# A change to a kernel

A Trainium2 kernel in Tile for eight cores. Each change is traced through the code before it is run; then its result is given, and at the end why.

## The inputs

From the reference program:

~~~python
kernel_name = 'mk_adj_preln_d2_adj_r2_6ce142'
_drawn_inputs = setup_float32
def setup_float32(seed: int=0):
    np.random.seed(seed)
    _w = jnp.asarray
    def _rec_inputs():
        import jax
        import jax.numpy as jnp
        _gk = jax.random.key(0)
        x = -0.0002928 + 1 * jax.random.normal(jax.random.fold_in(_gk, 1), (4096, 256), jnp.float32)
        _w = (1.0 + jnp.arange(4096, dtype=jnp.float32)) ** (-0.5)
        _w = _w / _w.mean()
        _pij = jnp.clip(0.000488281 * _w[:, None] * _w[None, :], 0.0, 1.0)
        _a = jax.random.uniform(jax.random.fold_in(_gk, 2), (4096, 4096)) < _pij
        _af = _a.astype(jnp.float32)
        adj = _af
        return (x, adj)
    x, adj = _rec_inputs()
    def _L0_gnn_setup():
        import jax, jax.numpy as jnp
        import numpy as np
        N = 4096
        D_IN = 256
        HEADS = 8
        DPH = 256 // HEADS
        EDGE_P = 0.01
        key = jax.random.key(0)
        k1, k2, k3 = jax.random.split(key, 3)
        H = jax.random.normal(k1, (N, D_IN), dtype=jnp.float32)
        adj = (jax.random.uniform(k2, (N, N)) < EDGE_P).astype(jnp.float32)
        limit = float(np.sqrt(6.0 / (D_IN + DPH)))
        W = jax.random.uniform(k3, (HEADS, D_IN, DPH), jnp.float32, -limit, limit)
        b = jnp.zeros((HEADS, DPH), jnp.float32)
        return {'H': H, 'adj': adj, 'W': W, 'b': b}
    _L0_gnn_all = _L0_gnn_setup()
    _L0_gnn_in = {k: v for k, v in _L0_gnn_all.items() if k in ('W', 'b')}
    del _L0_gnn_all
    def _L1_gnn_setup():
        import jax, jax.numpy as jnp
        import numpy as np
        N = 4096
        DIN = 256
        DOUT = 256
        key = jax.random.key(0)
        k1, k2, k3 = jax.random.split(key, 3)
        H_in = jax.random.normal(k1, (N, DIN), dtype=jnp.float32)
        u = jax.random.uniform(k2, (N, N), dtype=jnp.float32)
        upper = (u < 0.005).astype(jnp.float32)
        upper = jnp.triu(upper, k=1)
        A = upper + upper.T
        limit = np.sqrt(6.0 / (DIN + DOUT)).astype(np.float32)
        W = jax.random.uniform(k3, (DIN, DOUT), dtype=jnp.float32, minval=-limit, maxval=limit)
        return {'H_in': H_in, 'A': A, 'W': W}
    _L1_gnn_all = _L1_gnn_setup()
    _L1_gnn_in = {k: v for k, v in _L1_gnn_all.items() if k in ('W',)}
    del _L1_gnn_all
    return {'x': x, 'adj': adj, 'L0_gnn_W': _L0_gnn_in['W'], 'L0_gnn_b': _L0_gnn_in['b'], 'L1_gnn_W': _L1_gnn_in['W']}
def setup_float32(seed=0):
    import zlib
    import numpy as np
    out = dict(_drawn_inputs(seed))
    spreads = {'L0_gnn_b': (0.0, 0.1)}
    factors = {}
    for name, (base, spread) in spreads.items():
        noise = np.random.default_rng([zlib.crc32(name.encode()), seed]).standard_normal(out[name].shape)
        drawn = base * np.exp(spread * noise) if base else spread * noise
        out[name] = jnp.asarray(drawn.astype(out[name].dtype))
    for name, factor in factors.items():
        out[name] = (out[name] * factor).astype(out[name].dtype)
    return out
def setup_inputs():
    return {k: jnp.asarray(v).astype(jnp.bfloat16) for k, v in setup_float32(0).items()}
~~~

## The kernel

This version passes the check below.

~~~python
from concourse import bass, mybir
from concourse.libnrt import get_dma_mask_from_physical, logical_to_physical_core_id
from concourse.replica_groups import PhysicalAddress
from concourse.masks import make_identity
AF = mybir.ActivationFunctionType
ALU = mybir.AluOpType
ET = mybir.EngineType
ALL = ("core_a", "core_b", "hbm")
NT = 4
NC = 16
D = 256
HW = 272
def input_shard_spec():
    return {"x": (ALL, None), "adj": (ALL, None)}
def kernel(tc, ins, outs):
    nc = tc.nc
    bf = mybir.dt.bfloat16
    f32 = mybir.dt.float32
    x, adj = ins["x"], ins["adj"]
    W0, b0, W1 = ins["L0_gnn_W"], ins["L0_gnn_b"], ins["L1_gnn_W"]
    out = outs[0]
    groups = [list(range(8))]
    with (
        tc.sbuf_pool(name="sb", bufs=1) as sb,
        tc.sbuf_pool(name="wk", bufs=2) as wk,
        tc.psum_pool(name="tp", bufs=2) as tpp,
        tc.psum_pool(name="mm", bufs=2) as mmp,
        tc.psum_pool(name="l1", bufs=1) as l1p,
    ):
        xo = [sb.tile([128, D], bf, name=f"xo{t}") for t in range(NT)]
        an = [sb.tile([128, 4, 1024], bf, name=f"an{t}") for t in range(NT)]
        H = [sb.tile([128, 8, HW], bf, name=f"H{t}") for t in range(NT)]
        G = [sb.tile([128, 8, D], bf, name=f"G{t}") for t in range(NT)]
        O = [sb.tile([128, 8, D], bf, name=f"O{t}") for t in range(NT)]
        zz = sb.tile([128, D], bf, name="zz")
        adjT = [sb.tile([128, NC, 128], f32, name=f"adjT{t}") for t in range(NT)]
        x1 = [sb.tile([128, D], f32, name=f"x1_{t}") for t in range(NT)]
        xb = [sb.tile([128, D], f32, name=f"xb{t}") for t in range(NT)]
        g = [sb.tile([128, D], bf, name=f"g_{t}") for t in range(NT)]
        dinv = [sb.tile([128, 1], f32, name=f"dinv{t}") for t in range(NT)]
        w0 = sb.tile([128, 2, 8, 32], bf, name="w0")
        w1 = sb.tile([128, 2, D], bf, name="w1")
        bb = sb.tile([128, D], bf, name="bb")
        eps = sb.tile([128, 1], f32, name="eps")
        warm = sb.tile([128, 1], f32, name="warm")
        idb = sb.tile([128, 128], bf, name="idb")
        w0v = w0[:].rearrange("k c h e -> k c (h e)")
        def load_x(t):
            nc.sync.dma_start(out=xo[t][:], in_=x[t * 128 : (t + 1) * 128, :])
        def load_adj(t, q):
            r0 = t * 128 + q * 32
            return nc.sync.dma_start(
                out=an[t][:, q], in_=adj[r0 : r0 + 32, :].rearrange("i (p m) -> p i m", p=4)
            )
        def after(load, done):
            tc.add_manual_dep(
                load.ins,
                done.ins.name,
                mybir.DependencyInfo(mybir.DependencyClass.Sync, mybir.DependencyReason.DATA),
                reason="the broadcast takes the queue first",
            )
        def flip(t, q):
            src = an[t][:, q].bitcast(f32).rearrange("k (b t j c) -> k t c b j", b=2, t=4, j=16)
            nc.vector.transpose(out=adjT[t][:, :, 32 * q : 32 * q + 32], in_=src)
        def lhs(t, s):
            return adjT[t][:, s // 2].bitcast(bf).rearrange("k (n e) -> k n e", e=2)[:, :, s % 2]
        with (
            tc.collective(
                replica_groups=groups,
                shared_outs=[h[:, :, :D] for h in H] + [a[:] for a in G + O],
                sems=13,
            ) as cc,
            tc.manual_schedule(
                engines={ET.PE, ET.DVE, ET.Activation, ET.Pool, ET.SP}
            ),
        ):
            nsem = [0]
            def gather(dst, src, pattern="R (j s) f -> S (R j) s f", sizes={"j": 16}):
                sem = cc.sems[nsem[0]]
                nsem[0] += 1
                inc = cc.remote_dma_broadcast_einops(dst, src, remote_sem=sem, repeat=pattern, sizes=sizes)
                cc.wait_inc(sem, inc, acquire=[dst])
            def collect(dst, o):
                sem = cc.sems[nsem[0]]
                nsem[0] += 1
                for arm in tc.SwitchCoreId([ET.Pool], n=128):
                    rank = arm.logical % 8
                    root = logical_to_physical_core_id(arm.logical - rank, arm.node_id_4)
                    pa = PhysicalAddress.from_phys(root, node_id=arm.node_id_4)
                    cc.remote_dma(
                        dst[:, rank],
                        o[:],
                        remote_sem=sem,
                        pid=pa.pnc,
                        routing_id=pa.rid,
                        dma_engine_mask=get_dma_mask_from_physical(int(arm) % 128, root),
                    )
                    if rank == 0:
                        total = 0
                        for r in range(8):
                            peer = logical_to_physical_core_id(arm.logical + r, arm.node_id_4)
                            total += get_dma_mask_from_physical(peer, root).bit_count()
                        cc.wait_inc(sem, total, acquire=[dst[:]])
            nc.gpsimd.memset(zz[:], 0.0)
            nc.vector.memset(eps[:], 1e-5)
            nc.scalar.activation(out=warm[:], in_=eps[:], func=AF.Abs_reciprocal_sqrt)
            load_x(0)
            load_adj(0, 0)
            load_adj(0, 1)
            load_x(1)
            load_adj(0, 2)
            load_adj(0, 3)
            load_x(2)
            load_x(3)
            for t in range(NT):
                nc.gpsimd.memset(O[t][:], 0.0)
            for t in range(NT):
                nc.gpsimd.memset(H[t][:, :, D : D + 1], 1.0)
            make_identity(nc, idb[:])
            st0 = [sb.tile([128, 6], f32, name=f"st0_{t}") for t in range(NT)]
            mv0 = [sb.tile([128, 2], f32, name=f"mv0_{t}") for t in range(NT)]
            sc0 = [sb.tile([128, 1], f32, name=f"sc0_{t}") for t in range(NT)]
            hc = [sb.tile([128, D], f32, name=f"hc{t}") for t in range(NT)]
            hn = [sb.tile([128, D], bf, name=f"hn{t}") for t in range(NT)]
            def rsqrt(dst, src, bias):
                nc.scalar.activation(out=dst[:], in_=src, func=AF.Abs_reciprocal_sqrt, bias=bias)
            def norm(t):
                nc.vector.bn_stats(out=st0[t][:], in_=xo[t][:])
                nc.vector.bn_aggr(out=mv0[t][:], in_=st0[t][:])
                nc.vector.tensor_scalar(
                    out=hc[t][:], in0=xo[t][:], scalar1=mv0[t][:, 0:1], scalar2=0.0, op0=ALU.subtract, op1=ALU.max
                )
                rsqrt(sc0[t], mv0[t][:, 1:2], eps[:])
                done = nc.vector.tensor_scalar(
                    out=hn[t][:], in0=hc[t][:], scalar1=sc0[t][:], scalar2=None, op0=ALU.mult
                )
                gather(H[t][:, :, :D], hn[t][:])
                return done
            norm(0)
            flip(0, 0)
            flip(0, 1)
            done = norm(1)
            after(load_adj(1, 0), done)
            for q in range(1, 4):
                load_adj(1, q)
            flip(0, 2)
            flip(0, 3)
            norm(2)
            done = norm(3)
            load = nc.sync.dma_start(out=bb[:], in_=b0[:, :].flatten().partition_broadcast(128))
            after(load, done)
            load_adj(2, 0)
            for q in range(1, 4):
                load_adj(2, q)
            for c in range(2):
                nc.sync.dma_start(
                    out=w0[:, c], in_=W0[:, c * 128 : (c + 1) * 128, :].rearrange("h k e -> k h e")
                )
            for q in range(4):
                load_adj(3, q)
            nc.sync.dma_start(out=w1[:], in_=W1[:, :].rearrange("(c k) d -> k c d", c=2))
            for t in range(NT):
                nc.gpsimd.tensor_tensor(out=xb[t][:], in0=xo[t][:], in1=bb[:], op=ALU.add)
            for q in range(4):
                flip(1, q)
            for q in range(4):
                flip(2, q)
            later = []
            count = [0]
            def run_due():
                while later and later[0][0] <= count[0]:
                    later.pop(0)[1]()
            def step(fn):
                fn()
                count[0] += 1
                run_due()
            def at(delay, fn):
                later.append((count[0] + delay, fn))
                later.sort(key=lambda e: e[0])
            acc0 = {}
            acc1 = [l1p.tile([128, 512], f32, name=f"acc1_{t}") for t in range(NT)]
            def keep_warm(n):
                for _ in range(n):
                    nc.tensor.matmul(acc1[3][:, :D], zz[:, :128], zz[:], start=True, stop=True)
            def unit0(t, k, first, last):
                if first:
                    acc0[t] = mmp.tile([128, 512], f32, tag="mm", name=f"acc0_{t}")
                for s in range(8):
                    step(
                        lambda: nc.tensor.matmul(
                            acc0[t][:, : D + 1], lhs(t, 8 * k + s), H[k][:, s, : D + 1],
                            start=(first and s == 0), stop=(last and s == 7),
                        )
                    )
            def end0(t, d):
                acc = acc0[t]
                ah = wk.tile([128, D], bf, name="ah")
                mv = wk.tile([128, 2], f32, name="mv")
                st = wk.tile([128, 6], f32, name="st")
                sc = wk.tile([128, 1], f32, name="sc")
                ahT = wk.tile([128, 2, 128], bf, name="ahT")
                h1 = wk.tile([128, D], bf, name="h1")
                h1T = wk.tile([128, 2, 128], bf, name="h1T")
                nc.scalar.copy(out=ah[:], in_=acc[:, :D])
                rsqrt(dinv[t], acc[:, D : D + 1], 1.0)
                def turn(src, dst):
                    p = tpp.tile([128, 2, 128], bf, tag="tp", name="turn")
                    for c in range(2):
                        nc.tensor.transpose(p[:, c], src[:, c * 128 : (c + 1) * 128], idb[:])
                    nc.scalar.copy(out=dst[:], in_=p[:])
                def m1():
                    up = tpp.tile([128, D], f32, tag="tp", name="up")
                    for c in range(2):
                        nc.tensor.matmul(up[:], ahT[:, c], w0v[:, c], start=c == 0, stop=c == 1)
                    nc.vector.tensor_tensor(out=x1[t][:], in0=up[:], in1=xb[t][:], op=ALU.add)
                    nc.vector.bn_stats(out=st[:], in_=x1[t][:])
                    nc.vector.bn_aggr(out=mv[:], in_=st[:])
                    nc.vector.tensor_scalar(
                        out=h1[:], in0=x1[t][:], scalar1=mv[:, 0:1], scalar2=0.0, op0=ALU.subtract, op1=ALU.max
                    )
                    rsqrt(sc, mv[:, 1:2], eps[:])
                    nc.vector.tensor_tensor(out=sc[:], in0=sc[:], in1=dinv[t][:], op=ALU.mult)
                def m2():
                    gp = tpp.tile([128, D], f32, tag="tp", name="gp")
                    for c in range(2):
                        nc.tensor.matmul(gp[:], h1T[:, c], w1[:, c], start=c == 0, stop=c == 1)
                    nc.vector.tensor_scalar(
                        out=g[t][:], in0=gp[:], scalar1=sc[:], scalar2=None, op0=ALU.mult
                    )
                    gather(G[t][:], g[t][:])
                at(d[0], lambda: turn(ah, ahT))
                at(d[1], m1)
                at(d[2], lambda: turn(h1, h1T))
                at(d[3], m2)
            def unit1(t, k, c0=0, c1=D):
                for s in range(8):
                    step(
                        lambda: nc.tensor.matmul(
                            acc1[t][:, c0:c1], lhs(t, 8 * k + s), G[k][:, s, c0:c1],
                            start=(k == 0 and s == 0), stop=False,
                        )
                    )
            def end1(t, dst, c0=0, c1=D):
                w = c1 - c0
                nc.tensor.matmul(acc1[t][:, c0:c1], idb[:], g[t][:, c0:c1], start=False, stop=True)
                y = wk.tile([128, w], f32, name="y")
                o = sb.tile([128, w], bf, name=f"o{t}_{c0}")
                nc.scalar.activation(out=y[:], in_=acc1[t][:, c0:c1], func=AF.Relu, scale=dinv[t][:])
                nc.vector.tensor_tensor(out=o[:], in0=y[:], in1=x1[t][:, c0:c1], op=ALU.add)
                collect(dst, o)
                ov = out[:, :].rearrange("(r t p) d -> t p r d", r=8, t=4)[t]
                nc.sync.dma_start(out=ov, in_=dst[:])
            keep_warm(30)
            unit0(0, 0, True, False)
            unit0(0, 1, False, False)
            keep_warm(12)
            unit0(1, 0, True, False)
            unit0(1, 1, False, False)
            unit0(0, 2, False, False)
            unit0(1, 2, False, False)
            unit0(0, 3, False, True)
            end0(0, (8, 14, 30, 35))
            unit0(1, 3, False, True)
            end0(1, (8, 28, 52, 58))
            for q in range(4):
                at(8 + q, lambda q=q: flip(3, q))
            for k in range(4):
                unit0(2, k, k == 0, k == 3)
            end0(2, (5, 10, 31, 37))
            for k in range(4):
                unit0(3, k, k == 0, k == 3)
            end0(3, (5, 10, 27, 33))
            for k in range(2):
                for t in range(3):
                    unit1(t, k)
            for t in range(2):
                unit1(t, 2)
            for t in range(2):
                unit1(t, 3)
                end1(t, O[t])
            unit1(2, 2)
            unit1(2, 3)
            end1(2, O[2])
            for k in range(4):
                unit1(3, k)
            end1(3, O[3])
~~~

## The check

Each version is built for the chip and then run in the instruction-level simulator with its race detector on. The run must end, and the outputs must be finite and agree with the reference within bounds. A version can fail by a data race, a semaphore race, a deadlock, NaN or inf, wrong values, a read of memory that it has not written, or a refusal by the build. The simulator fills memory that was never written with NaN and refuses most reads of bytes that still belong to an earlier tile. Tile gives a tile its slot at its first write; tiles of one tag take their slots in the order in which the code first writes them, while other ready work may be reordered; a deadlock over slots is found when the kernel is built.

## Change 1, to the kernel above

~~~diff
--- before.py
+++ after.py
@@ -1,7 +1,7 @@
 from concourse import bass, mybir
 from concourse.libnrt import get_dma_mask_from_physical, logical_to_physical_core_id
+from concourse.masks import make_identity
 from concourse.replica_groups import PhysicalAddress
-from concourse.masks import make_identity
 AF = mybir.ActivationFunctionType
 ALU = mybir.AluOpType
 ET = mybir.EngineType
@@ -19,20 +19,17 @@
     x, adj = ins["x"], ins["adj"]
     W0, b0, W1 = ins["L0_gnn_W"], ins["L0_gnn_b"], ins["L1_gnn_W"]
     out = outs[0]
-    groups = [list(range(8))]
     with (
         tc.sbuf_pool(name="sb", bufs=1) as sb,
         tc.sbuf_pool(name="wk", bufs=2) as wk,
-        tc.psum_pool(name="tp", bufs=2) as tpp,
-        tc.psum_pool(name="mm", bufs=2) as mmp,
-        tc.psum_pool(name="l1", bufs=1) as l1p,
+        tc.psum_pool(name="mm", bufs=1) as mmp,
+        tc.psum_pool(name="tp", bufs=4) as tpp,
     ):
         xo = [sb.tile([128, D], bf, name=f"xo{t}") for t in range(NT)]
-        an = [sb.tile([128, 4, 1024], bf, name=f"an{t}") for t in range(NT)]
+        an = [[sb.tile([128, 4, 512], bf, name=f"an{t}_{h}") for h in range(2)] for t in range(NT)]
         H = [sb.tile([128, 8, HW], bf, name=f"H{t}") for t in range(NT)]
         G = [sb.tile([128, 8, D], bf, name=f"G{t}") for t in range(NT)]
         O = [sb.tile([128, 8, D], bf, name=f"O{t}") for t in range(NT)]
-        zz = sb.tile([128, D], bf, name="zz")
         adjT = [sb.tile([128, NC, 128], f32, name=f"adjT{t}") for t in range(NT)]
         x1 = [sb.tile([128, D], f32, name=f"x1_{t}") for t in range(NT)]
         xb = [sb.tile([128, D], f32, name=f"xb{t}") for t in range(NT)]
@@ -44,43 +41,43 @@
         eps = sb.tile([128, 1], f32, name="eps")
         warm = sb.tile([128, 1], f32, name="warm")
         idb = sb.tile([128, 128], bf, name="idb")
+        zz = sb.tile([128, D], bf, name="zz")
         w0v = w0[:].rearrange("k c h e -> k c (h e)")
+        acc0 = [mmp.tile([128, 512], f32, name=f"acc0_{t}") for t in range(NT)]
+        acc1 = [a[:, :D] for a in acc0]
         def load_x(t):
             nc.sync.dma_start(out=xo[t][:], in_=x[t * 128 : (t + 1) * 128, :])
-        def load_adj(t, q):
-            r0 = t * 128 + q * 32
-            return nc.sync.dma_start(
-                out=an[t][:, q], in_=adj[r0 : r0 + 32, :].rearrange("i (p m) -> p i m", p=4)
-            )
-        def after(load, done):
-            tc.add_manual_dep(
-                load.ins,
-                done.ins.name,
-                mybir.DependencyInfo(mybir.DependencyClass.Sync, mybir.DependencyReason.DATA),
-                reason="the broadcast takes the queue first",
-            )
-        def flip(t, q):
-            src = an[t][:, q].bitcast(f32).rearrange("k (b t j c) -> k t c b j", b=2, t=4, j=16)
-            nc.vector.transpose(out=adjT[t][:, :, 32 * q : 32 * q + 32], in_=src)
+        def load_adj(t, h):
+            rows = adj[t * 128 : (t + 1) * 128, :].rearrange("r (p b h m) -> p h r b m", p=4, b=2, h=2)
+            for p in range(4):
+                nc.sync.dma_start(
+                    out=an[t][h][32 * p : 32 * p + 32].rearrange("i q (b m) -> i (q b) m", b=2), in_=rows[p, h]
+                )
+        def flip(t, h, q):
+            src = an[t][h][:, q].bitcast(f32).rearrange("k (b t j c) -> k t c b j", b=2, t=2, j=16)
+            nc.vector.transpose(out=adjT[t][:, 8 * h : 8 * h + 8, q::4], in_=src)
+        def flips(t, h):
+            for q in range(4):
+                flip(t, h, q)
         def lhs(t, s):
             return adjT[t][:, s // 2].bitcast(bf).rearrange("k (n e) -> k n e", e=2)[:, :, s % 2]
         with (
             tc.collective(
-                replica_groups=groups,
+                replica_groups=[list(range(8))],
                 shared_outs=[h[:, :, :D] for h in H] + [a[:] for a in G + O],
-                sems=13,
+                sems=12,
             ) as cc,
-            tc.manual_schedule(
-                engines={ET.PE, ET.DVE, ET.Activation, ET.Pool, ET.SP}
-            ),
+            tc.manual_schedule(engines={ET.PE, ET.DVE, ET.Activation, ET.Pool, ET.SP}),
         ):
             nsem = [0]
-            def gather(dst, src, pattern="R (j s) f -> S (R j) s f", sizes={"j": 16}):
+            def gather(dst, src):
                 sem = cc.sems[nsem[0]]
                 nsem[0] += 1
-                inc = cc.remote_dma_broadcast_einops(dst, src, remote_sem=sem, repeat=pattern, sizes=sizes)
+                inc = cc.remote_dma_broadcast_einops(
+                    dst, src, remote_sem=sem, repeat="R (j s) f -> S (R j) s f", sizes={"j": 16}
+                )
                 cc.wait_inc(sem, inc, acquire=[dst])
-            def collect(dst, o):
+            def collect(dst, src):
                 sem = cc.sems[nsem[0]]
                 nsem[0] += 1
                 for arm in tc.SwitchCoreId([ET.Pool], n=128):
@@ -89,7 +86,7 @@
                     pa = PhysicalAddress.from_phys(root, node_id=arm.node_id_4)
                     cc.remote_dma(
                         dst[:, rank],
-                        o[:],
+                        src[:],
                         remote_sem=sem,
                         pid=pa.pnc,
                         routing_id=pa.rid,
@@ -101,29 +98,51 @@
                             peer = logical_to_physical_core_id(arm.logical + r, arm.node_id_4)
                             total += get_dma_mask_from_physical(peer, root).bit_count()
                         cc.wait_inc(sem, total, acquire=[dst[:]])
+            def rsqrt(dst, src, bias):
+                nc.scalar.activation(out=dst[:], in_=src, func=AF.Abs_reciprocal_sqrt, bias=bias)
+            def turn(src, dst):
+                p = tpp.tile([128, 2, 128], bf, tag="tp", name="turn")
+                for c in range(2):
+                    nc.tensor.transpose(p[:, c], src[:, c * 128 : (c + 1) * 128], idb[:])
+                nc.scalar.copy(out=dst[:], in_=p[:])
+            def times(lT, w):
+                p = tpp.tile([128, D], f32, tag="tp", name="prod")
+                for c in range(2):
+                    nc.tensor.matmul(p[:], lT[:, c], w[:, c], start=c == 0, stop=c == 1)
+                return p
+            def keep_warm(n):
+                for _ in range(n):
+                    nc.tensor.matmul(acc1[3], zz[:, :128], zz[:], start=True, stop=True)
             nc.gpsimd.memset(zz[:], 0.0)
             nc.vector.memset(eps[:], 1e-5)
             nc.scalar.activation(out=warm[:], in_=eps[:], func=AF.Abs_reciprocal_sqrt)
             load_x(0)
+            for c in range(2):
+                nc.sync.dma_start(
+                    out=w0[:, c], in_=W0[:, c * 128 : (c + 1) * 128, :].rearrange("h k e -> k h e")
+                )
             load_adj(0, 0)
-            load_adj(0, 1)
             load_x(1)
-            load_adj(0, 2)
-            load_adj(0, 3)
+            load_adj(1, 0)
             load_x(2)
             load_x(3)
-            for t in range(NT):
-                nc.gpsimd.memset(O[t][:], 0.0)
+            load_adj(2, 0)
+            load_adj(3, 0)
+            load_adj(0, 1)
+            nc.sync.dma_start(out=bb[:], in_=b0[:, :].flatten().partition_broadcast(128))
+            load_adj(1, 1)
+            load_adj(2, 1)
+            nc.sync.dma_start(out=w1[:], in_=W1[:, :].rearrange("(c k) d -> k c d", c=2))
+            load_adj(3, 1)
+            make_identity(nc, idb[:])
             for t in range(NT):
                 nc.gpsimd.memset(H[t][:, :, D : D + 1], 1.0)
-            make_identity(nc, idb[:])
             st0 = [sb.tile([128, 6], f32, name=f"st0_{t}") for t in range(NT)]
             mv0 = [sb.tile([128, 2], f32, name=f"mv0_{t}") for t in range(NT)]
             sc0 = [sb.tile([128, 1], f32, name=f"sc0_{t}") for t in range(NT)]
-            hc = [sb.tile([128, D], f32, name=f"hc{t}") for t in range(NT)]
-            hn = [sb.tile([128, D], bf, name=f"hn{t}") for t in range(NT)]
-            def rsqrt(dst, src, bias):
-                nc.scalar.activation(out=dst[:], in_=src, func=AF.Abs_reciprocal_sqrt, bias=bias)
+            hc = [sb.tile([128, D], bf, name=f"hc{t}") for t in range(NT)]
+            hT = [sb.tile([128, 2, 128], bf, name=f"hT{t}") for t in range(NT)]
+            hw = [sb.tile([128, D], bf, name=f"hw{t}") for t in range(NT)]
             def norm(t):
                 nc.vector.bn_stats(out=st0[t][:], in_=xo[t][:])
                 nc.vector.bn_aggr(out=mv0[t][:], in_=st0[t][:])
@@ -131,40 +150,10 @@
                     out=hc[t][:], in0=xo[t][:], scalar1=mv0[t][:, 0:1], scalar2=0.0, op0=ALU.subtract, op1=ALU.max
                 )
                 rsqrt(sc0[t], mv0[t][:, 1:2], eps[:])
-                done = nc.vector.tensor_scalar(
-                    out=hn[t][:], in0=hc[t][:], scalar1=sc0[t][:], scalar2=None, op0=ALU.mult
-                )
-                gather(H[t][:, :, :D], hn[t][:])
-                return done
-            norm(0)
-            flip(0, 0)
-            flip(0, 1)
-            done = norm(1)
-            after(load_adj(1, 0), done)
-            for q in range(1, 4):
-                load_adj(1, q)
-            flip(0, 2)
-            flip(0, 3)
-            norm(2)
-            done = norm(3)
-            load = nc.sync.dma_start(out=bb[:], in_=b0[:, :].flatten().partition_broadcast(128))
-            after(load, done)
-            load_adj(2, 0)
-            for q in range(1, 4):
-                load_adj(2, q)
-            for c in range(2):
-                nc.sync.dma_start(
-                    out=w0[:, c], in_=W0[:, c * 128 : (c + 1) * 128, :].rearrange("h k e -> k h e")
-                )
-            for q in range(4):
-                load_adj(3, q)
-            nc.sync.dma_start(out=w1[:], in_=W1[:, :].rearrange("(c k) d -> k c d", c=2))
-            for t in range(NT):
-                nc.gpsimd.tensor_tensor(out=xb[t][:], in0=xo[t][:], in1=bb[:], op=ALU.add)
-            for q in range(4):
-                flip(1, q)
-            for q in range(4):
-                flip(2, q)
+            def project(t):
+                p = times(hT[t], w0v)
+                nc.scalar.activation(out=hw[t][:], in_=p[:], func=AF.Copy, scale=sc0[t][:])
+                gather(H[t][:, :, :D], hw[t][:])
             later = []
             count = [0]
             def run_due():
@@ -177,110 +166,113 @@
             def at(delay, fn):
                 later.append((count[0] + delay, fn))
                 later.sort(key=lambda e: e[0])
-            acc0 = {}
-            acc1 = [l1p.tile([128, 512], f32, name=f"acc1_{t}") for t in range(NT)]
-            def keep_warm(n):
-                for _ in range(n):
-                    nc.tensor.matmul(acc1[3][:, :D], zz[:, :128], zz[:], start=True, stop=True)
-            def unit0(t, k, first, last):
-                if first:
-                    acc0[t] = mmp.tile([128, 512], f32, tag="mm", name=f"acc0_{t}")
+            def unit0(t, k):
                 for s in range(8):
                     step(
                         lambda: nc.tensor.matmul(
                             acc0[t][:, : D + 1], lhs(t, 8 * k + s), H[k][:, s, : D + 1],
-                            start=(first and s == 0), stop=(last and s == 7),
+                            start=(k == 0 and s == 0), stop=(k == 3 and s == 7),
                         )
                     )
             def end0(t, d):
                 acc = acc0[t]
-                ah = wk.tile([128, D], bf, name="ah")
                 mv = wk.tile([128, 2], f32, name="mv")
                 st = wk.tile([128, 6], f32, name="st")
                 sc = wk.tile([128, 1], f32, name="sc")
-                ahT = wk.tile([128, 2, 128], bf, name="ahT")
                 h1 = wk.tile([128, D], bf, name="h1")
                 h1T = wk.tile([128, 2, 128], bf, name="h1T")
-                nc.scalar.copy(out=ah[:], in_=acc[:, :D])
                 rsqrt(dinv[t], acc[:, D : D + 1], 1.0)
-                def turn(src, dst):
-                    p = tpp.tile([128, 2, 128], bf, tag="tp", name="turn")
-                    for c in range(2):
-                        nc.tensor.transpose(p[:, c], src[:, c * 128 : (c + 1) * 128], idb[:])
-                    nc.scalar.copy(out=dst[:], in_=p[:])
-                def m1():
-                    up = tpp.tile([128, D], f32, tag="tp", name="up")
-                    for c in range(2):
-                        nc.tensor.matmul(up[:], ahT[:, c], w0v[:, c], start=c == 0, stop=c == 1)
-                    nc.vector.tensor_tensor(out=x1[t][:], in0=up[:], in1=xb[t][:], op=ALU.add)
-                    nc.vector.bn_stats(out=st[:], in_=x1[t][:])
-                    nc.vector.bn_aggr(out=mv[:], in_=st[:])
-                    nc.vector.tensor_scalar(
-                        out=h1[:], in0=x1[t][:], scalar1=mv[:, 0:1], scalar2=0.0, op0=ALU.subtract, op1=ALU.max
-                    )
+                nc.vector.tensor_tensor(out=x1[t][:], in0=acc[:, :D], in1=xb[t][:], op=ALU.add)
+                nc.vector.bn_stats(out=st[:], in_=x1[t][:])
+                nc.vector.bn_aggr(out=mv[:], in_=st[:])
+                nc.vector.tensor_scalar(
+                    out=h1[:], in0=x1[t][:], scalar1=mv[:, 0:1], scalar2=0.0, op0=ALU.subtract, op1=ALU.max
+                )
+                def scale():
                     rsqrt(sc, mv[:, 1:2], eps[:])
+                    turn(h1, h1T)
                     nc.vector.tensor_tensor(out=sc[:], in0=sc[:], in1=dinv[t][:], op=ALU.mult)
-                def m2():
-                    gp = tpp.tile([128, D], f32, tag="tp", name="gp")
-                    for c in range(2):
-                        nc.tensor.matmul(gp[:], h1T[:, c], w1[:, c], start=c == 0, stop=c == 1)
-                    nc.vector.tensor_scalar(
-                        out=g[t][:], in0=gp[:], scalar1=sc[:], scalar2=None, op0=ALU.mult
-                    )
+                def send():
+                    p = times(h1T, w1)
+                    nc.vector.tensor_scalar(out=g[t][:], in0=p[:], scalar1=sc[:], scalar2=None, op0=ALU.mult)
                     gather(G[t][:], g[t][:])
-                at(d[0], lambda: turn(ah, ahT))
-                at(d[1], m1)
-                at(d[2], lambda: turn(h1, h1T))
-                at(d[3], m2)
-            def unit1(t, k, c0=0, c1=D):
+                at(d[0], scale)
+                at(d[1], send)
+            def unit1(t, k):
                 for s in range(8):
                     step(
                         lambda: nc.tensor.matmul(
-                            acc1[t][:, c0:c1], lhs(t, 8 * k + s), G[k][:, s, c0:c1],
-                            start=(k == 0 and s == 0), stop=False,
+                            acc1[t], lhs(t, 8 * k + s), G[k][:, s], start=(k == 0 and s == 0), stop=False
                         )
                     )
-            def end1(t, dst, c0=0, c1=D):
-                w = c1 - c0
-                nc.tensor.matmul(acc1[t][:, c0:c1], idb[:], g[t][:, c0:c1], start=False, stop=True)
-                y = wk.tile([128, w], f32, name="y")
-                o = sb.tile([128, w], bf, name=f"o{t}_{c0}")
-                nc.scalar.activation(out=y[:], in_=acc1[t][:, c0:c1], func=AF.Relu, scale=dinv[t][:])
-                nc.vector.tensor_tensor(out=o[:], in0=y[:], in1=x1[t][:, c0:c1], op=ALU.add)
-                collect(dst, o)
-                ov = out[:, :].rearrange("(r t p) d -> t p r d", r=8, t=4)[t]
-                nc.sync.dma_start(out=ov, in_=dst[:])
-            keep_warm(30)
-            unit0(0, 0, True, False)
-            unit0(0, 1, False, False)
-            keep_warm(12)
-            unit0(1, 0, True, False)
-            unit0(1, 1, False, False)
-            unit0(0, 2, False, False)
-            unit0(1, 2, False, False)
-            unit0(0, 3, False, True)
-            end0(0, (8, 14, 30, 35))
-            unit0(1, 3, False, True)
-            end0(1, (8, 28, 52, 58))
-            for q in range(4):
-                at(8 + q, lambda q=q: flip(3, q))
-            for k in range(4):
-                unit0(2, k, k == 0, k == 3)
-            end0(2, (5, 10, 31, 37))
-            for k in range(4):
-                unit0(3, k, k == 0, k == 3)
-            end0(3, (5, 10, 27, 33))
-            for k in range(2):
-                for t in range(3):
+            def end1(t):
+                nc.tensor.matmul(acc1[t], idb[:], g[t][:], start=False, stop=True)
+                y = wk.tile([128, D], f32, name="y")
+                o = sb.tile([128, D], bf, name=f"o{t}")
+                nc.scalar.activation(out=y[:], in_=acc1[t], func=AF.Relu, scale=dinv[t][:])
+                nc.vector.tensor_tensor(out=o[:], in0=y[:], in1=x1[t][:], op=ALU.add)
+                collect(O[t], o)
+                nc.sync.dma_start(
+                    out=out[:, :].rearrange("(r t p) d -> t p r d", r=8, t=4)[t], in_=O[t][:]
+                )
+            keep_warm(10)
+            norm(0)
+            turn(hc[0], hT[0])
+            keep_warm(1)
+            project(0)
+            norm(1)
+            flips(0, 0)
+            keep_warm(6)
+            turn(hc[1], hT[1])
+            keep_warm(2)
+            project(1)
+            keep_warm(3)
+            norm(2)
+            flips(1, 0)
+            norm(3)
+            flips(2, 0)
+            unit0(0, 0)
+            unit0(1, 0)
+            turn(hc[2], hT[2])
+            keep_warm(4)
+            project(2)
+            unit0(2, 0)
+            turn(hc[3], hT[3])
+            unit0(0, 1)
+            project(3)
+            for t in range(NT):
+                nc.gpsimd.tensor_tensor(out=xb[t][:], in0=xo[t][:], in1=bb[:], op=ALU.add)
+            unit0(1, 1)
+            unit0(2, 1)
+            flips(3, 0)
+            unit0(3, 0)
+            unit0(3, 1)
+            flips(0, 1)
+            unit0(0, 2)
+            unit0(0, 3)
+            flip(1, 1, 0)
+            flip(1, 1, 1)
+            end0(0, (15, 20))
+            flip(1, 1, 2)
+            flip(1, 1, 3)
+            unit0(1, 2)
+            unit0(1, 3)
+            flips(2, 1)
+            end0(1, (15, 20))
+            unit0(2, 2)
+            unit0(2, 3)
+            flips(3, 1)
+            end0(2, (15, 20))
+            unit0(3, 2)
+            unit0(3, 3)
+            end0(3, (15, 20))
+            for k in range(3):
+                for t in range(2):
                     unit1(t, k)
             for t in range(2):
-                unit1(t, 2)
-            for t in range(2):
                 unit1(t, 3)
-                end1(t, O[t])
-            unit1(2, 2)
-            unit1(2, 3)
-            end1(2, O[2])
-            for k in range(4):
-                unit1(3, k)
-            end1(3, O[3])
+                end1(t)
+            for t in range(2, NT):
+                for k in range(4):
+                    unit1(t, k)
+                end1(t)
~~~

### Trace

1. Diff in order.
 - Pools: `mm` becomes bufs=1 holding four `acc0_{t}`, `tp` becomes bufs=4, `l1` goes. `acc1` becomes a view of `acc0`.
 - `an` splits into halves `an{t}_{h}` of [128, 4, 512]; `load_adj` and `flip` get new index maps, and `flips` is new.
 - `sems` goes from 13 to 12.
 - `turn`, `times` and `keep_warm` move out; DMA order changes and `after` goes.
 - The `O[t]` memsets go.
 - `norm` stops at `hc` (now bf16); `hT`, `hw` and `project` are new, and W0 is applied before the gather.
 - `end0` loses its W0 stage; `end1` loses its column range; the unit order changes.

2. PSUM space. Four `acc0` tiles of 512 fp32 are 2 KiB, one bank each, so 4 banks. Tag `tp` has 4 buffers padded to a bank, so 4 more. The total is 8 of 8, the same as 2+2+4 before. It fits.

3. Does `load_adj` still place the right elements? `p=4, b=2, h=2` leaves m=256, so `rows[p, h]` is [128, 2, 256]. The destination is [32, 8, 256]; both hold 65536 elements. The shapes differ, but the passing `load_adj` also put [4, 32, 1024] into [128, 1024], so the DMA goes by flattened order there. Row r lands at r = 4i+q. On the SBUF side only dim 0 steps partitions. Partition 32p+i, slot q holds row 4i+q, columns 1024p + 512b + 256h + m.

4. `flip(t, h, q)`: 512 bf16 are 256 fp32 = b 2, t 2, j 16, c 4. The output is `adjT[t][:, 8 * h : 8 * h + 8, q::4]`, shape [128, 8, 32], matching 2·4 by 2·16. Column i of the block goes to free position 4i+q, which is row 4i+q, so the natural row order is restored. Four calls q=0..3 fill all 128 columns. The input keeps four free dims, as before; the output merely gains a step of 4.

5. Does `lhs` match the gathered order? Slot n = 8h+4t+c, so s = 8k+... picks k = 2h+t. Partition 32p+16b+j, inner index s: column 1024p+512b+128k+8j+s, which is rank 2p+b, tile k, row 8j+s. The gather pattern `R (j s) f -> S (R j) s f` puts that row at the same place. Values k=0,1 need half 0 and k=2,3 need half 1. `unit0(0, 2)` follows `flips(0, 1)`; `unit0(1, 2)` follows all four `flip(1, 1, q)`; `unit0(3, 0)` follows `flips(3, 0)`. Correct.

6. Arithmetic. Before: A·(relu·scale)·W0. Now `hw` = (hc·W0)·sc0 and then A·hw. Row scaling commutes with the right multiply, so only rounding moves. Column D of H is still 1.0 from the Pool memset and outside the gather's `:D`, so `dinv` still sees the degree. `x1` is acc plus `xb`. The `AF.Copy` with a [128, 1] scale follows `out = func(scale * in + bias)`. No value fault.

7. Aliased accumulators. `acc1[t]` overwrites `acc0[t]` with `start=True` in `unit1(t, 0)`. Could that destroy acc before `end0` reads it? The readers `rsqrt(dinv[t], acc[:, D : D + 1], 1.0)` and the `x1` add are traced earlier, and Tile makes the matmul wait for them. `keep_warm` writes bank 3, and its last call precedes `unit0(3, 0)`, which starts with `start=True`. ScalarE and VectorE both read one bank in `end0`; the Trainium skill's PSUM page calls that a collision if simultaneous, but Tile serializes two engines on one bank of one tensor.

8. Slots of `tp` and `wk`. Each `turn` is read out by an ACT copy and each `prod` by ACT or DVE, all emitted beside it. `end0(0)` is followed by 16 steps, then `end0(1)`, then `send` of tile 0 at step 20, four steps into `unit0(2, 2)`. `end0(2)` comes after 16 steps, so the first `h1` slot has its last reader already traced. `end0(3)` finds tile 1's slot free likewise. No cycle shows.

9. PE order against gathers. `end0(3)` sends G[3] at step 20 of the `unit1` run, inside `unit1(0, 1)`. The first use is `unit1(0, 3)`, after 48 steps. G[2] is sent four steps into `unit1(0, 0)`, and first used from step 32. Every producer precedes its reader on PE.

10. Semaphores. Four H gathers, four G gathers and four collects use indices 0 to 11. Twelve exactly; the earlier 13 had one spare. Each keeps its own semaphore.

11. SBUF. `an` is 4·2·4 KiB = 32 KiB, unchanged. `hc`, `hT`, `hw` take 2 KiB each against 4+2 before, and `ah`, `ahT` go. No growth.

12. Moved loads. `w0` is queued before the first `project`, `bb` is queued before the `xb` adds, and `w1` before the first `send`. The removed `after` edges ordered only queue use; the data reads keep Tile's own dependencies. The identity is written on Pool before the first `turn` reads it.

13. Removed memsets of `O`. Who writes O now? Only `cc.remote_dma(dst[:, rank], ...)`, addressed to `root = logical_to_physical_core_id(arm.logical - rank, ...)`. Rank 0's O[t] gets eight slices `[:, 0]` to `[:, 7]`, and rank 0 alone waits for `total`. On ranks 1 to 7 no core writes a byte of O.

14. Do ranks 1 to 7 read it? `nc.sync.dma_start(out=..., in_=O[t][:])` stands outside the `SwitchCoreId` arms, so every rank stores all of [128, 8, 256]. Previously rank 3, for example, stored the zeros from `nc.gpsimd.memset(O[t][:], 0.0)`. Now its source is memory never written, filled with NaN. G has no such case: its broadcast reaches all ranks and each waits before use.

15. Could those stores be harmless? Rank 0 holds the full result, and zeros on the others passed earlier, so their values are evidently not compared. The read itself still happens on seven cores. No printed line guards it by rank; whether the simulator objects to a DMA that only copies such bytes is not in the printed lines.

16. Weighing. Layout, banks, semaphores, slots and order all hold. The one fault found is certain on every schedule: seven ranks store O[0] after its only initialiser was removed. The forecast is a read of never-written memory at the first O store on a non-root core, with NaN as its other name. Some chance of passing remains if only the root's output is examined.

Verdict before the run: it reads memory that it has not written, or goes out of bounds (chance of passing: 30 in 100).

### Result

The version read memory that it had not written, or went out of bounds.

~~~text
concourse.bass_interp.WorkerFailure: Worker process crashed during simulation: 2 (exit code 1), 3 (exit code 1), 4 (exit code 1), 5 (exit code 1), 7 (exit code 1), 8 (exit code 1)
Worker 2 raised RuntimeError: Attempt to read data for sbuf tensor O0_126 (id: 26) accessed memory that's uninitialized
(The other workers' errors are in this exception's `raised`, and on stderr.)
~~~

## Trying a fix

Steps 13 and 14 found it, and step 16 weighed it: Worker 2's message names `O0_126`, the tile `O[0]`, as uninitialized when read. A repair can give every core's four O tiles a local write before the collects, as the removed `nc.gpsimd.memset(O[t][:], 0.0)` did.

~~~diff
--- before.py
+++ after.py
@@ -138,4 +138,5 @@
             for t in range(NT):
                 nc.gpsimd.memset(H[t][:, :, D : D + 1], 1.0)
+                nc.gpsimd.memset(O[t][:], 0.0)
             st0 = [sb.tile([128, 6], f32, name=f"st0_{t}") for t in range(NT)]
             mv0 = [sb.tile([128, 2], f32, name=f"mv0_{t}") for t in range(NT)]
~~~

The four memsets define all bytes of O on every core, so each store has a source. They stand on Pool before the first gather and all collects, as in the passing version. No space or semaphore is added. The remaining risk is a fault in the stores or collects of later tiles, or a wrong value, which the early crash hid. Chance of passing: 88 in 100.

The patched version was refused by the build.

~~~text
(StreamTranspose: I-274)Source Kernel "test_kernel:timed_kernel"File "kernel.py",line 58 [INTERNAL_ERROR] [NCC_IXCG824] StreamTranspose src pattern num_elem must be 1 - Please open a support ticket at https:/issues/new. You may also be able to obtain more information using the 'XLA_IR_DEBUG' and 'XLA_HLO_DEBUG' environment variables.
~~~

### A second try, on top of the first

The first fault is gone from the report; the build now refuses another one. `NCC_IXCG824` names line 58, the `nc.vector.transpose` of `flip`: a count in its source pattern must be 1. The source has four free dims, t 2, c 4, b 2, j 16. The passing `flip` also had four, but wrote `32 * q : 32 * q + 32` at step 1; change 1 made the output `q::4`, step 4, because `load_adj` puts row 4i+q in slot q. The message does not print which count it tests, so likely the stepped output forbids the fourth source dim. A repair has to restore the unit step, which needs row 32q+i in slot q, and can drop a source dim by one call per t. The halves stay.

~~~diff
--- before.py
+++ after.py
@@ -49,12 +49,14 @@
             nc.sync.dma_start(out=xo[t][:], in_=x[t * 128 : (t + 1) * 128, :])
         def load_adj(t, h):
-            rows = adj[t * 128 : (t + 1) * 128, :].rearrange("r (p b h m) -> p h r b m", p=4, b=2, h=2)
-            for p in range(4):
-                nc.sync.dma_start(
-                    out=an[t][h][32 * p : 32 * p + 32].rearrange("i q (b m) -> i (q b) m", b=2), in_=rows[p, h]
-                )
+            for q in range(4):
+                r0 = t * 128 + q * 32
+                rows = adj[r0 : r0 + 32, :].rearrange("i (p b h m) -> b h p i m", p=4, b=2, h=2)
+                for b in range(2):
+                    nc.sync.dma_start(out=an[t][h][:, q, 256 * b : 256 * b + 256], in_=rows[b, h])
         def flip(t, h, q):
             src = an[t][h][:, q].bitcast(f32).rearrange("k (b t j c) -> k t c b j", b=2, t=2, j=16)
-            nc.vector.transpose(out=adjT[t][:, 8 * h : 8 * h + 8, q::4], in_=src)
+            for u in range(2):
+                n0 = 8 * h + 4 * u
+                nc.vector.transpose(out=adjT[t][:, n0 : n0 + 4, 32 * q : 32 * q + 32], in_=src[:, u])
         def flips(t, h):
             for q in range(4):
~~~

Each transpose now has three free source dims, 4, 2 and 16, and writes four slots of 32 adjacent columns, a simpler pattern than the passing one. Row 32q+i returns to column 32q+i, so `lhs` keeps its meaning. The loads take the passing form, 4 by 32 rows onto 128 partitions, in eight DMAs per half. The unprinted condition behind the refusal is the main risk; the extra DMAs add a smaller one. Chance of passing: 80 in 100.

The patched version passed the check.

The run confirms both patches together; it was not run on a chip. Both reported faults are gone. Given up are change 1's row order, `q::4`, its single transpose per `flip`, four DMAs per half, now eight, and its removal of the `O` memsets. The first try's "every core's four O tiles" is too wide: rank 0's get all eight slices. The second try's "has to restore the unit step" guesses at an unprinted condition; step and split were never run apart.

## Why change 1 failed

A store is a read of its source, and the check refuses such a read of unwritten SBUF memory. `nc.sync.dma_start(... in_=O[t][:])` stands after the join on all ranks. Only the `if rank == 0:` arm announces `total`; the join pads the other arms, so the wait is met there without any data. In the first kernel the memsets protected these stores: the other ranks stored zeros.

The second rule belongs to the build: for some transposes a count in the source pattern must be 1. Its exact condition is not printed. The first kernel's four-dim source passed with a unit-step output, and change 1's, with step 4, was refused. With three source dims and unit step it is accepted, so either edit may have been the deciding one. Change 1 has the same `flip` as the refused version, and mending O alone with the memsets did not get it built.

On a chip (not run) the seven cores would copy whatever their SBUF held into their own `out`, while rank 0's bytes would be right. To that copy only the checker objects.

The trace in hindsight. The forecast was right about the first fault, and by the real cause; steps 13 and 14 decided it.

One phrase of step 13 is false: rank 0 is not alone in waiting for `total`. Its arm alone announces that count, but the store after the join waits on every rank, and the padding meets that wait on the other seven. The forecast does not rest on this.

Step 4 gets the indices right, but passes over the build: "merely gains a step of 4" treats the new form as harmless, and step 16's "Layout" among the things that "hold" is too strong, since the transpose was refused once the first fault was mended. The patched version changes both the step and the source's dims.

Step 15 left open whether a copying DMA counts as a read; the message settles that it does. Its inference that other ranks' values are "evidently not compared" stays a guess: the patched version stores zeros there again, as the first kernel did. The trace put the bad read on seven cores; the message lists six failed workers and does not tie worker numbers to ranks.

To carry over. When a memset that looks redundant is removed from a buffer filled by remote sends, list for each core who writes it and who still reads it; a gather to one root leaves the other cores' copies unwritten. When an access pattern changes, right indices are not enough: the build must also accept its dims and steps.
